# A change to a kernel

A Trainium2 kernel in Tile. Each change is traced through the code before it is run; then its result is given, and at the end why.

## The inputs

From the reference program:

~~~python
kernel_name = 'mk_adaln_d2_jaxref_r8_28c836'
~~~

The reference program's inputs, by name, type and shape:

~~~text
L0_attn_x: float32 [8, 256, 128]
L0_attn_w_qkv: float32 [384, 128]
L0_attn_w_gated: float32 [128, 128]
L0_attn_w_proj: float32 [128, 128]
L0_attn_gn_weight: float32 [128]
L0_attn_gn_bias: float32 [128]
L0_ffn_Wg: float32 [128, 8]
L0_ffn_W1: float32 [8, 128, 512]
L0_ffn_b1: float32 [8, 512]
L0_ffn_W2: float32 [8, 512, 128]
L0_ffn_b2: float32 [8, 128]
L0_c: float32 [8, 128]
L0_wmod: float32 [128, 768]
L1_attn_Wq: float32 [128, 128]
L1_attn_Wk: float32 [128, 128]
L1_attn_Wv: float32 [128, 128]
L1_attn_Wo: float32 [128, 128]
L1_ffn_router_w: float32 [8, 128]
L1_ffn_router_b: float32 [8]
L1_ffn_gate_w: float32 [8, 512, 128]
L1_ffn_up_w: float32 [8, 512, 128]
L1_ffn_down_w: float32 [8, 128, 512]
L1_c: float32 [8, 128]
L1_wmod: float32 [128, 768]
~~~

## The kernel

This version passes the check below. Parts that the changes do not touch are left out, as marked.

~~~python
from contextlib import ExitStack
import numpy as np
import concourse.bass as bass
import concourse.tile as tile
from concourse import mybir
from concourse.masks import make_causal_mask, make_identity
from concourse._compat import with_exitstack
FP = mybir.dt.float32
BF = mybir.dt.bfloat16
I32 = mybir.dt.int32
U32 = mybir.dt.uint32
AF = mybir.ActivationFunctionType
ALU = mybir.AluOpType
AX = mybir.AxisListType
P = 128
B, T, C = 8, 256, 128
NH, HD = 16, 8
NE, FF = 8, 512
NFC = FF // P
G = 4
GT = B * T // G
NTL = GT // P
HG = 2
HT = HG * NTL
NB = (2 * G * NTL * P + NE * (P - 1)) // P
EARLY = -(-(2 * HT * P - NE * (P - 1)) // P)
NS = (2 * HT * P + NE * (P - 1)) // P
LATE = NB - EARLY
CHUNKS = [(j, min(j + 3, EARLY)) for j in range(0, EARLY, 3)]
# ... lines 30 to 33 left out
AHEAD = 16
# ... lines 35 to 48 left out
def kernel_body(
# ... lines 50 to 60 left out
    l1_wr: bass.AP,
    l1_br: bass.AP,
    l1_ew: bass.AP,
    l1_c: bass.AP,
    l1_wmod: bass.AP,
    rope: bass.AP,
    headcols: bass.AP,
    headdiag: bass.AP,
    headpairs: bass.AP,
    out: bass.AP,
):
    nc = tc.nc
    const = ctx.enter_context(tc.tile_pool(name="const", bufs=1))
    ew = ctx.enter_context(tc.tile_pool(name="ew", bufs=6))
    wk = ctx.enter_context(tc.tile_pool(name="wk", bufs=2))
    sm = ctx.enter_context(tc.tile_pool(name="sm", bufs=3))
    ps = ctx.enter_context(tc.tile_pool(name="ps", bufs=2, space=bass.MemoryType.PSUM))
    def load(name, src, tag=None):
        t = const.tile(list(src.shape), FP, tag=tag or name, name=name)
# ... lines 80 to 82 left out
    x_view = x_in.rearrange("(g t p) c -> g p t c", p=P, t=NTL)
    out_view = out.rearrange("(g t p) c -> g p t c", p=P, t=NTL)
    xg.append(load("x0", x_view[0]))
    c0_sb = load("c0", l0_c)
    wmod0_sb = load("wmod0", l0_wmod, "wmod")
    w0_sb = load("w0", l0_w)
    rope_sb = load("rope", rope)
    for g in range(1, G):
        xg.append(load(f"x{g}", x_view[g]))
    cols_sb = load("cols", headcols)
    diag_sb = load("diag", headdiag)
    pairs_sb = load("pairs", headpairs)
    gn_sb = load("gn", l0_gn)
    wg_sb = load("wg", l0_wg)
    b2_sb = load("b2", l0_b2)
    c1_sb = load("c1", l1_c)
    wmod1_sb = load("wmod1", l1_wmod, "wmod")
    w1a_sb = load("w1a", l1_w)
    wr_sb = load("wr", l1_wr)
    br_sb = const.tile([P, NE], FP, tag="br", name="br_sb")
# ... lines 103 to 108 stand in the diff
    nc.vector.tensor_copy(ident16, ident)
    cmask = const.tile([P, P], BF, tag="cmask", name="cmask")
    make_causal_mask(nc, cmask, mask_val=-1e30)
    tri = const.tile([P, P], FP, tag="tri", name="tri")
    nc.gpsimd.memset(tri, 1.0)
    nc.gpsimd.affine_select(
        out=tri, in_=tri, compare_op=ALU.is_ge, fill=0.0, base=0,
        pattern=[[1, P]], channel_multiplier=-1,
    )
    mhalf = const.tile([P, NTL], FP, tag="mhalf", name="mhalf")
    nc.gpsimd.memset(mhalf, -0.5)
    iota = const.tile([P, NE], FP, tag="iota", name="iota")
    nc.gpsimd.iota(iota, pattern=[[1, NE]], base=0, channel_multiplier=0,
                   allow_small_or_imprecise_dtypes=True)
    before16 = const.tile([P, P], BF, tag="before16", name="before16")
    upto = const.tile([P, NE, NE], FP, tag="upto", name="upto")
    marks = const.tile([P, 2, NE, HT], FP, tag="marks", name="marks")
    row16 = const.tile([P, P], BF, tag="row16", name="row16")
    block = const.tile([P, NB], FP, tag="block", name="block")
    token_row = const.tile([P, 1], FP, tag="token_row", name="token_row")
# ... lines 129 to 134 stand in the diff
        vtiles.append(vzt)
        vz.append(vzt[:, : 4 * P].rearrange("p (j c) -> p j c", j=4))
        vd.append(
            vzt.rearrange("p (j x) -> p j x", x=P + HD)[:, :, :P]
            .rearrange("p j (i m) -> p j i m", i=4)[:, :, :, :HD]
        )
    ones16 = const.tile([P, P], BF, tag="ones16", name="ones16")
    zmax, tag_no = [], [0]
    for u in range(2):
        zmax.append(const.tile([P, 4, 4, 32], BF, tag=f"zmax{u}", name=f"zmax{u}"))
    def bank(tag, name):
        return ps.tile([P, 512], FP, tag=tag, name=name, bufs=NSC if tag == "sc" else 8 - NSC)
    sides = []
    def tick():
        for side in list(sides):
            if next(side, True):
                sides.remove(side)
    def hop(step):
        for _ in range(PACE.get(step, 1)):
            yield
    def ticks(step):
        for _ in range(PACE.get(step, 1)):
            tick()
    def settle():
        while sides:
            tick()
    def blanks():
# ... lines 162 to 166 left out
        nc.gpsimd.affine_select(
            out=before16, in_=before16, compare_op=ALU.is_gt, fill=0.0, base=0,
            pattern=[[1, P]], channel_multiplier=-1,
        )
        nc.gpsimd.memset(upto, 1.0)
        nc.gpsimd.affine_select(
            out=upto, in_=upto, compare_op=ALU.is_ge, fill=0.0, base=0,
            pattern=[[1, NE], [-1, NE]], channel_multiplier=0,
        )
        for half in range(2):
            nc.gpsimd.iota(marks[:, half], pattern=[[0, NE], [P, HT]], base=P - 1 + half,
                           channel_multiplier=0, allow_small_or_imprecise_dtypes=True)
        nc.gpsimd.iota(row16, pattern=[[1, P]], base=0, channel_multiplier=0,
                       allow_small_or_imprecise_dtypes=True)
        nc.gpsimd.iota(block, pattern=[[1, NB]], base=0, channel_multiplier=0,
                       allow_small_or_imprecise_dtypes=True)
# ... lines 183 to 191 stand in the diff
            nc.gpsimd.memset(z, 0.0)
    made = {}
    def modulation(layer, c_sb, wmod_sb):
        sc = const.tile([P, B], FP, tag=f"sc{layer}", name=f"sc{layer}")
        nc.scalar.activation(sc, c_sb, AF.Silu)
        yield from hop("mod.silu")
        pm = bank("sc", f"pmod{layer}")
        pmv = pm[:, : 4 * B].rearrange("p (s b) -> p s b", s=4)
        for s in range(4):
            nc.tensor.matmul(pmv[:, s, :], lhsT=wmod_sb[:, s, :], rhs=sc, start=True, stop=True)
        mod = const.tile([P, 4, B], FP, tag=f"mod{layer}", name=f"mod{layer}")
# ... lines 203 to 205 left out
        gates = const.tile([P, B, 2, P], FP, tag=f"gates{layer}", name=f"gates{layer}")
        rows = const.tile([P, B, 2, P], FP, tag="rows", name=f"rows{layer}")
        made[layer] = (mod, gates, rows)
        for b in range(0, B, 2):
            yield from hop("mod.next")
            if b % 4 == 0:
                scb = wk.tile([P, 4, P], FP, tag="hm", name=f"scb{layer}_{b}")
                nc.vector.tensor_copy(scb, sc[:, b : b + 4].unsqueeze(2).to_broadcast([P, 4, P]))
                yield from hop("mod.scb")
            pg = bank("sc", f"pg{layer}_{b}")
# ... lines 216 to 223 left out
            nc.scalar.activation(size, pg, AF.Abs, scale=2.0)
            nc.vector.scalar_tensor_tensor(
                gates[:, b : b + 2].rearrange("p b s c -> p (b s c)"),
                size, 0.5, sign, ALU.max, ALU.mult,
            )
            yield from hop("mod.rows")
            pr = bank("sc", f"pr{layer}_{b}")
# ... lines 231 to 236 left out
            nc.scalar.copy(rows[:, b : b + 2, 0, :], prv[:, :, 0, :])
            nc.scalar.activation(rows[:, b : b + 2, 1, :], prv[:, :, 1, :], AF.Identity, bias=1.0)
    def transposed(key, tiles):
        pt = bank("sc", f"pt_{key}")
        for t, src in enumerate(tiles):
            nc.tensor.transpose(pt[:, t * P : (t + 1) * P], src, ident)
        return pt
    def inv_std(key, var, n):
        ve = sm.tile([P, n], FP, tag=f"ve{n}", name=f"ve_{key}")
        nc.vector.tensor_scalar(ve, var, EPS, None, ALU.add)
        rstd = sm.tile([P, n], FP, tag=f"rstd{n}", name=f"rstd_{key}")
# ... lines 248 to 262 stand in the diff
                nc.vector.tensor_scalar(
                    xn[:, t, :], xg[g][:, t, :], mv[:, t, 0:1], rstd[:, t : t + 1],
                    ALU.subtract, ALU.mult,
# ... lines 266 to 277 stand in the diff
        for n in range(2):
            b = 2 * g + n
            nc.scalar.activation(
                hT[:, n * T : (n + 1) * T], pt[:, n * T : (n + 1) * T], AF.Identity,
# ... lines 282 to 288 stand in the diff
        return p
    def by_token(name, hT, w):
        p = bank("sc", name)
        pv = p.rearrange("p (t c) -> p t c", t=NTL)
        for t in range(NTL):
            nc.tensor.matmul(
                pv[:, t, :], lhsT=hT[:, t * P : (t + 1) * P], rhs=w, start=True, stop=True
            )
        return pv
    def add_gated(key, g, gates, which, y, tmp=None, add=nc.gpsimd):
        if tmp is None:
            tmp = wk.tile([P, NTL, P], FP, tag="t3", name=f"res_{key}", bufs=1)
        for n in range(2):
            gt = gates[:, 2 * g + n, which, :].unsqueeze(1).to_broadcast([P, 2, P])
            nc.vector.tensor_tensor(
                tmp[:, 2 * n : 2 * n + 2, :], y[:, 2 * n : 2 * n + 2, :], gt, ALU.mult
            )
        add.tensor_tensor(xg[g], xg[g], tmp, ALU.add)
    def masked(name, src):
        nc.gpsimd.affine_select(
            out=src, in_=src, compare_op=ALU.is_ge, fill=0.0, base=0,
            pattern=[[0, 4], [1, P]], channel_multiplier=-1,
        )
    def placed(name, tag, src):
        z = wk.tile([P, 4, T], FP, tag=tag, name=name)
        for j in range(4):
            col = cols_sb[:, 0, j : j + 1]
            if j % 2 == 0:
                nc.scalar.activation(z[:, j, :], src, AF.Copy, scale=col)
            else:
                nc.gpsimd.tensor_scalar(z[:, j, :], src, col, 1.0, ALU.mult, ALU.mult)
# ... lines 320 to 323 left out
    routed, halfway = {}, {}
    def route(layer, half, ready, wr, bias):
        key = f"r{layer}_{half}"
        sh = [P, HT, NE]
        both = sm.tile([P, HT + 1, NE], BF, tag="both", name=f"both_{key}", bufs=2)
        nc.gpsimd.memset(both[:, HT, :], 0.0)
        lg = sm.tile(sh, FP, tag="lg", name=f"lg_{key}", bufs=2)
        mx = sm.tile(sh, FP, tag="mx", name=f"mx_{key}", bufs=2)
        mi = sm.tile(sh, U32, tag="mi", name=f"mi_{key}", bufs=2)
        for u in range(HG):
            g = HG * half + u
            while g not in ready:
                yield
            tiles = slice(u * NTL, (u + 1) * NTL)
            got = []
            hm = wk.tile([P, NTL, P], FP, tag="hm", name=f"hm_{key}_{u}")
            yield from modulated_norm(f"{key}_{u}", g, layer, SB, CB, got, hm)
            (hT,) = got
            p = bank("sc", f"plg_{key}_{u}")
            pv = p[:, : NTL * NE].rearrange("p (t e) -> p t e", t=NTL)
            for t in range(NTL):
# ... lines 345 to 351 stand in the diff
            if bias is None:
                nc.vector.tensor_copy(lg[:, tiles, :], pv)
            else:
                nc.vector.tensor_tensor(
                    lg[:, tiles, :], pv, bias.unsqueeze(1).to_broadcast([P, NTL, NE]), ALU.add
                )
# ... lines 358 to 364 stand in the diff
        for k in range(2):
            nc.vector.tensor_tensor(
                pick[:, k], iota.unsqueeze(1).to_broadcast(sh),
                at[:, k, :].unsqueeze(2).to_broadcast(sh), ALU.is_equal,
            )
        nc.vector.tensor_tensor(both[:, :HT, :], pick[:, 0], pick[:, 1], ALU.add)
# ... lines 371 to 377 stand in the diff
        for t in range(HT):
            nc.tensor.matmul(
                pc[:, t + 1 :, :], lhsT=ones16,
# ... lines 381 to 391 stand in the diff
            base2 = sm.tile([P, NE], FP, tag="base2", name=f"base2_{key}", bufs=1)
            past = sm.tile([P, 3, NE], FP, tag="past", name=f"past_{key}", bufs=1)
            known = sm.tile([P, NS], FP, tag="known", name=f"known_{key}", bufs=1)
            halfway[layer] = (left, base2, past, known)
        else:
# ... lines 397 to 403 stand in the diff
            nc.vector.tensor_tensor(total, count, left, ALU.add)
            count = total
        nc.vector.tensor_tensor(
            big, count.unsqueeze(2).to_broadcast([P, NE, HT]), marks[:, half], ALU.is_gt
        )
        need = sm.tile([P, NE], FP, tag="need", name=f"need_{key}", bufs=2)
        nc.vector.tensor_reduce(need, big, AX.X, ALU.add)
        nc.vector.tensor_tensor(big, upto, need.unsqueeze(1).to_broadcast([P, NE, NE]), ALU.mult)
        ends = sm.tile([P, NE], FP, tag="ends", name=f"ends_{key}", bufs=2)
        nc.vector.tensor_reduce(ends, big, AX.X, ALU.add)
# ... lines 414 to 420 stand in the diff
            all_full = ends[:, NE - 1 : NE]
            nc.vector.tensor_tensor(step, iota, ends, ALU.subtract)
            nc.vector.tensor_scalar(step, step, all_full, float(P), ALU.add, ALU.mult)
            nc.vector.scalar_tensor_tensor(
                over, need.unsqueeze(1).to_broadcast(sh), float(P), pos[:, :HT, :],
                ALU.mult, ALU.is_le,
            )
            nc.vector.tensor_tensor(
                over, over, step.unsqueeze(1).to_broadcast(sh), ALU.mult
            )
            nc.vector.scalar_tensor_tensor(
                at_slot, first.unsqueeze(1).to_broadcast(sh), float(P), pos[:, :HT, :],
                ALU.mult, ALU.add,
            )
        else:
            nc.vector.tensor_tensor(step, first, iota, ALU.subtract)
            nc.vector.tensor_scalar(step, step, float(NE - 1), float(P), ALU.add, ALU.mult)
            nc.vector.tensor_tensor(
                over, pos[:, :HT, :], left.unsqueeze(1).to_broadcast(sh), ALU.add
            )
            nc.vector.scalar_tensor_tensor(
                over, over, float(P), step.unsqueeze(1).to_broadcast(sh), ALU.is_ge, ALU.mult
            )
            nc.vector.tensor_tensor(
                at_slot, pos[:, :HT, :], base2.unsqueeze(1).to_broadcast(sh), ALU.add
            )
        nc.vector.tensor_tensor(at_slot, at_slot, over, ALU.add)
        mine = wk.tile([P, 2, HT, NE], FP, tag="mine", name=f"mine_{key}", bufs=1)
        nc.vector.tensor_tensor(
            mine, pick, at_slot.unsqueeze(1).to_broadcast([P, 2, HT, NE]), ALU.mult
        )
        slot_f = sm.tile([P, 2, HT], FP, tag="slf", name=f"slf_{key}", bufs=2)
        nc.vector.tensor_reduce(slot_f, mine, AX.X, ALU.add)
        slot = sm.tile([P, 2, HT], I32, tag="slot", name=f"slot_{key}")
        nc.vector.tensor_copy(slot, slot_f)
        row = sm.tile([P, 2, HT], I32, tag="row", name=f"row_{key}", bufs=2)
        nc.vector.tensor_tensor(row, slot, low_bits, ALU.bitwise_and)
        part = sm.tile([P, 2, 2, HT], FP, tag="part", name=f"part_{key}")
# ... lines 459 to 465 stand in the diff
        if half == 0:
            nc.vector.tensor_scalar(behind[:, 0, :], ends, token_row[:, 0:1], None, ALU.is_le)
            nc.vector.tensor_reduce(ex_f, behind[:, 0, :], AX.X, ALU.add)
            nc.vector.tensor_copy(ex, ex_f)
        else:
            nc.vector.tensor_tensor(past[:, 2, :], past[:, 2, :], ends, ALU.add)
            nc.vector.tensor_scalar(behind, past, token_row[:, 0:1], None, ALU.is_le)
# ... lines 473 to 479 stand in the diff
        )[..., :n_blocks]
        nc.vector.tensor_tensor(
            owner[:, 1],
            block[:, lo : lo + n_blocks].unsqueeze(1).unsqueeze(1).to_broadcast(per),
            part[:, 0].unsqueeze(3).to_broadcast(per), ALU.is_equal,
        )
        nc.vector.tensor_scalar(owner[:, 0], owner[:, 1], token_row[:, 0:1], None, ALU.mult)
# ... lines 487 to 493 stand in the diff
                for k in range(2):
                    hot = sm.tile([P, P], BF, tag="hot", name=f"hot_{key}_{k}_{t}", bufs=4)
                    nc.vector.tensor_scalar(
                        hot, row16, part[:, 1, k, t : t + 1], None, ALU.is_equal
                    )
                    hots.append(hot)
            if t == 2:
                pown = bank("sc", f"pown_{key}")[:, : 2 * n_blocks].rearrange(
                    "p (i j) -> p i j", i=2
                )
            if t >= 2:
                for k in range(2):
                    nc.tensor.matmul(
                        pown, lhsT=hots[2 * (t - 2) + k], rhs=owner[:, :, k, t - 2, :],
# ... lines 508 to 522 stand in the diff
            nc.vector.tensor_copy(past[:, 0, :], ends)
            nc.vector.tensor_scalar(past[:, 1, :], iota, all_full, 1.0, ALU.add, ALU.add)
# ... lines 525 to 539 stand in the diff
        j = gathered.get(layer, 0)
        q = CHUNK_OF[j]
        t = j - CHUNKS[q][0]
        if t == 0:
            raw[layer, q] = wk.tile(
                [P, NTL, P], FP, tag="xr", name=f"xr_{layer}_{q}", bufs=AHEAD // NTL
            )
        half = int(j >= EARLY)
        token = routed[layer, half][4]
        col = j - half * EARLY
        gathered[layer] = j + 1
        nc.gpsimd.indirect_dma_start(
            out=raw[layer, q][:, t, :], out_offset=None,
            in_=xs[: HT * P, :] if half == 0 else xs[:, :],
# ... lines 554 to 564 stand in the diff
            a, b = CHUNKS[q]
            while gathered[layer] < b:
                if known_rows(layer, gathered[layer]):
                    gather(layer)
                else:
                    tick()
            n = b - a
            key = f"{layer}_{q}"
            xr = raw[layer, q]
            pt = transposed(f"s{key}", [xr[:, t, :] for t in range(n)])
            xT = wk.tile([P, NTL, P], FP, tag="t2", name=f"xT_{key}")
            nc.scalar.copy(xT[:, :n, :].rearrange("p t c -> p (t c)"), pt[:, : n * P])
            return xT
        full = []
        def matrices(j):
            ex = routed[layer, int(j >= EARLY)][3]
            src = blob[bass.ds(
                nc.sync.value_load(ex[j : j + 1, 0:1], min_val=0, max_val=NE - 1), 1
# ... lines 583 to 587 left out
            nc.sync.dma_start(out=we[:, : 2 * FF], in_=src[:, : 2 * FF])
            wd = wk.tile([P, FF], FP, tag="a", name=f"wd_{layer}_{j}", bufs=8)
            nc.sync.dma_start(out=wd, in_=src[:, 2 * FF :])
            return we, wd
        def leave(j, w2, h, yr):
            py = bank("sc", f"py_{layer}_{j}")[:, :P]
            for fc in range(NFC):
                nc.tensor.matmul(
                    py, lhsT=h[:, fc, :], rhs=w2[:, fc * C : (fc + 1) * C],
                    start=(fc == 0), stop=(fc == NFC - 1),
# ... lines 598 to 651 stand in the diff
            if at < HT:
                if t == 0:
                    accs.append(wk.tile([P, NTL, P], FP, tag="y0", name=f"acc_{key}_{u}"))
                yk = wk.tile([P, 2, P], FP, tag="yk", name=f"yk_{key}_{at}", bufs=4)
                yks[at] = yk
                for k in range(2):
                    nc.gpsimd.indirect_dma_start(
                        out=yk[:, k, :], out_offset=None,
                        in_=ys[: NS * P, :] if half == 0 else ys[:, :],
                        in_offset=bass.IndirectOffsetOnAxis(
                            ap=slot[:, k, at : at + 1], axis=0
# ... lines 663 to 672 stand in the diff
                            pw[:NE, j * P : (j + 1) * P], gw[:, 0, u * NTL + j, :], ident
                        )
                    gwT = wk.tile([P, GT], FP, tag="t3", name=f"gwT_{key}_{u}", bufs=1)[:NE, :]
                    nc.scalar.copy(gwT, pw[:NE, :])
                yk, acc = yks[at - 2], accs[u]
# ... lines 678 to 684 stand in the diff
                acc[:, t, :], yk[:, 1, :], w[:, 1, at - 2 : at - 1], acc[:, t, :],
                ALU.mult, ALU.add,
            )
# ... lines 688 to 700 stand in the diff
        t1 = wk.tile([P, 2, T], FP, tag="t1", name=f"{name}_1")
        t2 = wk.tile([P, 2, T], FP, tag="t2", name=f"{name}_2")
        for dst, wt, i in ((t1, w, tab), (t2, ws, tab + 1)):
            p = by_channel(f"p{name}{i}", wt, hT).rearrange("p (b t) -> p b t", b=2)
            nc.vector.tensor_tensor(
                dst, p, rope_sb[:, i, :].unsqueeze(1).to_broadcast([P, 2, T]), ALU.mult
            )
        r = wk.tile([P, GT], FP, tag=name[0] + "r", name=name)
        nc.gpsimd.tensor_tensor(r.rearrange("p (b t) -> p b t", b=2), t1, t2, ALU.add)
        return r
    def retention(groups, finished):
        grp, row = {}, {}
        rows = [(g, n) for g in groups for n in range(2)]
        def project(g):
# ... lines 715 to 717 left out
            (hT,) = got
            qr = rotated(f"q{key}", WQ, WQS, hT, 0)
            yield from hop("a0.q")
            kr = rotated(f"k{key}", WK, WKS, hT, 2)
            yield from hop("a0.k")
            v = wk.tile([P, NTL, P], FP, tag="v0", name=f"v_{key}")
            nc.scalar.copy(v, by_token(f"pv_{key}", hT, WV))
            y = wk.tile([P, 2, T], FP, tag="y0", name=f"y_{key}")
            S = wk.tile([P, 2, P], FP, tag="S", name=f"S_{key}")
            grp[g] = (hT, qr, kr, v, S, y)
            yield from hop("a0.v")
            pk = bank("sc", f"pk_{key}")
# ... lines 730 to 734 left out
            pS = bank("sc", f"pS_{key}")
# ... lines 736 to 744 left out
        def place(at):
# ... lines 746 to 749 left out
        def scores(at, c):
# ... lines 751 to 754 left out
            for i in range(4):
                part = slice(32 * i, 32 * i + 32)
                sc = bank("sc", f"rs_{g}_{n}_{c}_{i}").rearrange("p (j t) -> p j t", j=4)
                nc.tensor.matmul(
                    sc, lhsT=kr[part, t0 : t0 + P], rhs=z[part, :, c * P : (c + 1) * P],
# ... lines 760 to 773 left out
        def sums(at, c, as_):
# ... lines 775 to 783 left out
            for j in range(4):
                for i in range(4):
                    part = slice(32 * i, 32 * i + 32)
# ... lines 787 to 794 left out
        def normed(g, n):
            yield from hop("n.begin")
            key = f"a0_{g}"
            hT, y = grp[g][0], grp[g][5]
# ... lines 799 to 826 left out
            rstd = inv_std(f"gn{key}", pq[:, 0:2], 2)
# ... lines 828 to 845 left out
        for step, _ in enumerate(project(groups[0])):
# ... lines 847 to 849 left out
        for at, (g, n) in enumerate(rows):
# ... lines 851 to 868 left out
        for half in range(2):
# ... lines 870 to 884 left out
    class Attention:
# ... lines 886 to 933 left out
        def maxima(self, at, c, k):
            g, n = self.rows[at]
            row = self.row[at]
# ... lines 937 to 939 left out
            for i in range(4):
                sc = bank("sc", f"sm_{tag}_{i}").rearrange("p (j s) -> p j s", j=4)
                if k == c:
                    nc.tensor.matmul(
                        sc, lhsT=ident16, rhs=cmask.unsqueeze(1).to_broadcast([P, 4, P]),
# ... lines 945 to 948 left out
            for i in range(4):
                part = slice(32 * i, 32 * i + 32)
# ... lines 951 to 975 left out
                pt = ps.tile([P, 4, P], BF, tag="sc", name=f"pz_{g}_{n}_{c}", bufs=NSC)
# ... lines 977 to 984 left out
        def weights(self, at, c, k):
# ... lines 986 to 989 left out
            for i in range(4):
                part = slice(32 * i, 32 * i + 32)
                sc = bank("sc", f"se_{tag}_{i}").rearrange("p (j t) -> p j t", j=4)
# ... lines 993 to 995 left out
            for i in range(4):
                part = slice(32 * i, 32 * i + 32)
# ... lines 998 to 1008 left out
        def sums(self, at, c, k, es):
            g, n = self.rows[at]
            row = self.row[at]
# ... lines 1012 to 1067 left out
        def run(self):
            last = None
            rows = self.rows
            for at in range(len(rows)):
# ... lines 1072 to 1074 left out
                for r, (c, k) in enumerate(ROUNDS):
# ... lines 1076 to 1081 left out
                    ticks("att.maxima")
# ... lines 1083 to 1085 left out
                    if r == 0 and prep < len(rows):
                        self.place_k(prep)
                    if r == 1 and nxt < len(rows):
                        self.place_q(nxt)
                    ticks("att.sums")
            self.sums(*last)
    def hidden1(tag, we, xT):
        pg = bank("sc", f"pg_{tag}").rearrange("p (f t) -> p f t", f=NFC)
        pu = bank("sc", f"pu_{tag}").rearrange("p (f t) -> p f t", f=NFC)
        for i, p in enumerate((pg, pu)):
            for fc in range(NFC):
# ... lines 1097 to 1100 left out
        sg = wk.tile([P, NFC, P], FP, tag="t1", name=f"sg_{tag}")
        nc.scalar.activation(sg, pg, AF.Silu)
        h = wk.tile([P, NFC, P], FP, tag="hs", name=f"h_{tag}", bufs=3)
        nc.vector.tensor_tensor(h, pu, sg, ALU.mult)
        return h
    with tc.manual_schedule():
        sides.append(modulation(0, c0_sb, wmod0_sb))
        sides.append(blanks())
        kept, mixed, attended = set(), set(), set()
        def routing(half, *rest):
            yield from route(rest[0], half, *rest[1:])
            if half == 0:
                yield from begun(rest[0])
        for half in range(2):
            sides.append(routing(half, 0, kept, wg_sb, None))
        retention(range(G), kept.add)
        while 0 not in begin:
            tick()
        def later_modulation():
            while (0, 1) not in routed:
                yield
            yield from modulation(1, c1_sb, wmod1_sb)
# ... lines 1123 to 1133 stand in the diff
        while 1 not in begin:
# ... lines 1135 to 1142 stand in the diff
    p = np.arange(P)
    head, dim = p // HD, p % HD
    half = (dim // 2 * 2).astype(f)
    t = np.arange(T, dtype=f)
    inv_freq = (f(1.0) / f(10000.0) ** (half / f(HD))).astype(f)
    angle = (inv_freq[:, None] * t[None, :]).astype(np.float64)
    cos, sin = np.cos(angle), np.sin(angle)
    base = ((half + f(0.4) * f(HD)) / f(1.4 * HD)).astype(np.float64)
    power = (np.arange(T) - T // 2) / 512.0
    scale = base[:, None] ** power[None, :]
# ... lines 1153 to 1155 left out
    fq = scale * decay
    fk = HD**-0.5 / (scale * decay)
    rope = np.stack([cos * fq, sign * sin * fq, cos * fk, sign * sin * fk], axis=1).astype(f)
    place = (head[:, None] % 4 == np.arange(4)[None, :]).astype(np.float64)
    cols = np.stack([place, place * HD**-0.5], axis=1).astype(f)
    same = (head[:, None] == head[None, :]).astype(np.float64)
    diag = np.stack([same, same / HD], axis=1).astype(f)
    pairs = np.zeros((P, 2, 2, P))
    for c in range(P):
        at = 32 * (c // 32) + 16 * (c // HD % 2)
# ... lines 1166 to 1168 left out
def _laid_out(i):
    a = {k: np.asarray(v) for k, v in i.items()}
    pairs = np.arange(C) ^ 1
    wq, wk, wv = np.split(a["L0_attn_w_qkv"], 3, axis=0)
    l0_w = [wq.T, wq[pairs].T, wk.T, wk[pairs].T, wv.T, a["L0_attn_w_gated"].T, a["L0_attn_w_proj"].T]
    l1_w = [a[f"L1_attn_{n}"].T for n in ("Wq", "Wk", "Wv", "Wo")]
    def mods(w):
        return w.reshape(C, 6, C)[:, list(MOD_ORDER), :]
    return {
        "x_in": a["L0_attn_x"].reshape(B * T, C),
        "l0_w": np.stack(l0_w, axis=1),
        "l0_gn": np.stack([a["L0_attn_gn_weight"], a["L0_attn_gn_bias"]], axis=1),
        "l0_wg": a["L0_ffn_Wg"],
        "l0_ew": np.concatenate(
# ... lines 1183 to 1187 left out
            axis=2,
# ... lines 1189 to 1195 left out
        "l1_ew": np.concatenate(
# ... lines 1197 to 1201 left out
            axis=2,
# ... lines 1203 to 1207 left out
def kernel(**inputs):
# ... lines 1209 to 1212 left out
    for name, a in _laid_out(inputs).items():
        a = np.ascontiguousarray(a)
        arrays[f"in_{name}_dram"] = a
        args.append(
            nc.dram_tensor(
# ... lines 1218 to 1220 left out
    args.append(nc.dram_tensor("out_0_dram", (B * T, C), FP, kind="ExternalOutput").ap())
# ... lines 1222 to 1225 left out
~~~

## The check

Each version is built for the chip and then run in the instruction-level simulator with its race detector on. The run must end, and the outputs must be finite and agree with the reference within bounds. A version can fail by a data race, a semaphore race, a deadlock, NaN or inf, wrong values, a read of memory that it has not written, or a refusal by the build. The simulator fills memory that was never written with NaN and refuses most reads of bytes that still belong to an earlier tile. Tile gives a tile its slot at its first write; tiles of one tag take their slots in the order in which the code first writes them, while other ready work may be reordered; a deadlock over slots is found when the kernel is built. The race detector takes semaphore waits and drains, with what follows from them, as order. Queue order serves between TensorE's matmuls and transposes, except in the row-tile case below; on another engine it does not order a compute instruction's write after an earlier compute instruction's read, whatever the distance. It also counts as data races, when nothing orders them, two engines on one PSUM bank and 32-partition quadrant, reads included; two matmuls from different row tiles of one tiling mode into one bank and quadrant; and two Pool instructions in which different Q7 cores both read or both write the same 16 partitions, the cores being counted from each operand's start partition. A wait on an engine's compute instruction covers its earlier compute instructions. Most reads of SBUF or PSUM bytes last written under another tensor's name are refused, padding included.

## Change 1, to the kernel above

~~~diff
--- before.py
+++ after.py
@@ -103,6 +103,7 @@
     nc.sync.dma_start(out=br_sb, in_=l1_br.partition_broadcast(P))
     xs = tc.dram_tile([G * GT, C], FP, name="xs")
     ys = tc.dram_tile([NB * P, C], FP, name="ys")
+    yt = tc.dram_tile([NB * P + 2 * G * GT, C], FP, name="yt")
     ident = const.tile([P, P], FP, tag="ident", name="ident")
     make_identity(nc, ident)
     ident16 = const.tile([P, P], BF, tag="ident16", name="ident16")
@@ -129,6 +130,8 @@
     token_tile = const.tile([P, 2, 2, HT], FP, tag="token_tile", name="token_tile")
     low_bits = const.tile([P, 2, HT], I32, tag="low_bits", name="low_bits")
     seven = const.tile([P, 1], I32, tag="seven", name="seven")
+    slot_no = const.tile([P, NB], FP, tag="slot_no", name="slot_no")
+    token_bits = const.tile([P, LATE], I32, tag="token_bits", name="token_bits")
     vz, vd, vtiles = [], [], []
     for t in range(NTL):
         vzt = const.tile([P, 4 * (P + HD)], FP, tag=f"vz{t}", name=f"vz{t}")
@@ -183,9 +186,13 @@
         nc.gpsimd.iota(token_row, pattern=[[0, 1]], base=0, channel_multiplier=1,
                        allow_small_or_imprecise_dtypes=True)
         for half in range(2):
-            nc.gpsimd.iota(token_tile[:, half], pattern=[[0, 2], [1, HT]], base=half * HT,
-                           channel_multiplier=0, allow_small_or_imprecise_dtypes=True)
+            nc.gpsimd.iota(token_tile[:, half], pattern=[[2 * HT, 2], [1, HT]],
+                           base=NB + half * HT, channel_multiplier=0,
+                           allow_small_or_imprecise_dtypes=True)
         nc.gpsimd.iota(low_bits, pattern=[[0, 2], [0, HT]], base=P - 1, channel_multiplier=0)
+        nc.gpsimd.iota(slot_no, pattern=[[P, NB]], base=0, channel_multiplier=1,
+                       allow_small_or_imprecise_dtypes=True)
+        nc.gpsimd.iota(token_bits, pattern=[[0, LATE]], base=2 * HT * P - 1, channel_multiplier=0)
         nc.gpsimd.iota(seven, pattern=[[0, 1]], base=NE - 1, channel_multiplier=0)
         yield from hop("blanks")
         for z in zmax:
@@ -248,15 +255,16 @@
         nc.gpsimd.tensor_tensor(rstd, ve, mhalf[:, :n], ALU.pow)
         return rstd
     def modulated_norm(key, g, layer, shift, scale, got, hm=None):
+        part = key[: 4 if key[0] == "r" else 2]
         st = sm.tile([P, NTL, 6], FP, tag="lnst", name=f"lnst_{key}", bufs=2)
         mv = sm.tile([P, NTL, 2], FP, tag="lnmv", name=f"lnmv_{key}")
         for t in range(NTL):
             nc.vector.bn_stats(st[:, t, :], xg[g][:, t, :])
-        yield from hop(f"{key[:2]}.stats")
+        yield from hop(f"{part}.stats")
         for t in range(NTL):
             nc.vector.bn_aggr(mv[:, t, :], st[:, t, :])
         rstd = inv_std(key, mv[:, :, 1], NTL)
-        yield from hop(f"{key[:2]}.rstd")
+        yield from hop(f"{part}.rstd")
         xn = wk.tile([P, NTL, P], FP, tag="xn", name=f"xn_{key}")
         for n in range(2):
             for t in (2 * n, 2 * n + 1):
@@ -266,12 +274,12 @@
                 )
             if hm is not None:
                 b, rows = 2 * g + n, made[layer][2]
-                part = hm[:, 2 * n : 2 * n + 2, :]
+                rows_n = hm[:, 2 * n : 2 * n + 2, :]
                 sc, sh = (rows[:, b, i, :].unsqueeze(1).to_broadcast([P, 2, P]) for i in (1, 0))
-                nc.gpsimd.tensor_tensor(part, xn[:, 2 * n : 2 * n + 2, :], sc, ALU.mult)
-                nc.gpsimd.tensor_tensor(part, part, sh, ALU.add)
-            yield from hop(f"{key[:2]}.xn")
-        yield from hop(f"{key[:2]}.turn")
+                nc.gpsimd.tensor_tensor(rows_n, xn[:, 2 * n : 2 * n + 2, :], sc, ALU.mult)
+                nc.gpsimd.tensor_tensor(rows_n, rows_n, sh, ALU.add)
+            yield from hop(f"{part}.xn")
+        yield from hop(f"{part}.turn")
         pt = transposed(key, [xn[:, t, :] for t in range(NTL)])
         hT = wk.tile([P, GT], FP, tag="hT", name=f"hT_{key}", bufs=3)
         mod = made[layer][0]
@@ -282,7 +290,7 @@
                 bias=mod[:, shift, b : b + 1], scale=mod[:, scale, b : b + 1],
             )
         got.append(hT)
-        yield from hop(f"{key[:2]}.hT")
+        yield from hop(f"{part}.hT")
     def by_channel(name, w, hT):
         p = bank("sc", name)
         nc.tensor.matmul(p, lhsT=w, rhs=hT, start=True, stop=True)
@@ -345,7 +353,7 @@
                 nc.tensor.matmul(
                     pv[:, t, :], lhsT=hT[:, t * P : (t + 1) * P], rhs=wr, start=True, stop=True
                 )
-            yield from hop(f"r{layer}.logits")
+            yield from hop(f"{key}.logits")
             nc.scalar.dma_start(
                 out=xs.rearrange("(g t p) c -> g p t c", p=P, t=NTL)[g], in_=hm
             )
@@ -358,7 +366,7 @@
             for t in range(u * NTL, (u + 1) * NTL):
                 nc.vector.max(mx[:, t, :], lg[:, t, :])
                 nc.vector.max_index(mi[:, t, :], mx[:, t, :], lg[:, t, :])
-            yield from hop(f"r{layer}.top")
+            yield from hop(f"{key}.top")
         at = sm.tile([P, 2, HT], FP, tag="at", name=f"at_{key}", bufs=2)
         nc.vector.tensor_copy(at, mi[:, :, 0:2].rearrange("p t k -> p k t"))
         pick = wk.tile([P, 2, HT, NE], FP, tag="pick", name=f"pick_{key}")
@@ -371,7 +379,7 @@
         w = sm.tile([P, 4, HT], FP, tag="w2", name=f"w2_{key}")
         d, e = w[:, 2, :], w[:, 3, :]
         nc.vector.tensor_tensor(d, mx[:, :, 1], mx[:, :, 0], ALU.subtract)
-        yield from hop(f"r{layer}.both")
+        yield from hop(f"{key}.both")
         nc.scalar.activation(e, d, AF.Exp)
         pc = bank("sc", f"pc_{key}")[:, : (HT + 1) * NE].rearrange("p (t e) -> p t e", e=NE)
         nc.tensor.matmul(pc, lhsT=before16, rhs=both, start=True, stop=False, skip_group_check=True)
@@ -381,11 +389,11 @@
                 rhs=both[:, t, :].unsqueeze(1).to_broadcast([P, HT - t, NE]),
                 start=False, stop=(t == HT - 1), skip_group_check=True,
             )
-        yield from hop(f"r{layer}.count")
+        yield from hop(f"{key}.count")
         nc.vector.tensor_scalar(d, e, 1.0, None, ALU.add)
         nc.vector.reciprocal(w[:, 0, :], d)
         nc.vector.tensor_tensor(w[:, 1, :], e, w[:, 0, :], ALU.mult)
-        pos = sm.tile([P, HT + 1, NE], FP, tag="pos", name=f"pos_{key}", bufs=2)
+        pos = sm.tile([P, HT + 1, NE], FP, tag="pos", name=f"pos_{key}", bufs=1)
         nc.vector.tensor_copy(pos, pc)
         if half == 0:
             left = sm.tile([P, NE], FP, tag="left", name=f"left_{key}", bufs=1)
@@ -397,7 +405,7 @@
             while layer not in halfway:
                 yield
             left, base2, past, known = halfway[layer]
-        big = sm.tile([P, NE, NE], FP, tag="big", name=f"big_{key}", bufs=2)
+        big = sm.tile([P, NE, NE], FP, tag="big", name=f"big_{key}", bufs=1)
         count = pos[:, HT, :]
         if half == 1:
             total = sm.tile([P, NE], FP, tag="total", name=f"total_{key}", bufs=1)
@@ -414,7 +422,7 @@
         first = sm.tile([P, NE], FP, tag="first", name=f"first_{key}", bufs=2)
         nc.vector.tensor_tensor(first, ends, need, ALU.subtract)
         step = sm.tile([P, NE], FP, tag="step", name=f"step_{key}", bufs=2)
-        yield from hop(f"r{layer}.ends")
+        yield from hop(f"{key}.ends")
         at_slot = sm.tile(sh, FP, tag="lg", name=f"as_{key}", bufs=2)
         over = sm.tile(sh, FP, tag="over", name=f"over_{key}", bufs=1)
         if half == 0:
@@ -459,7 +467,7 @@
         nc.vector.tensor_copy(part[:, 1], row)
         nc.vector.tensor_tensor(part[:, 0], slot_f, part[:, 1], ALU.subtract)
         nc.vector.tensor_scalar(part[:, 0], part[:, 0], 1.0 / P, None, ALU.mult)
-        yield from hop(f"r{layer}.part")
+        yield from hop(f"{key}.part")
         ex = sm.tile([P, 1], I32, tag="ex", name=f"ex_{key}")
         ex_f = sm.tile([P, 1], FP, tag="exf", name=f"exf_{key}", bufs=1)
         behind = sm.tile([P, 3, NE], FP, tag="behind", name=f"behind_{key}", bufs=1)
@@ -473,7 +481,7 @@
             nc.vector.tensor_reduce(ex_f, behind, AX.XY, ALU.add)
             nc.vector.tensor_scalar(ex, ex_f, float(3 * NE - 1), None, ALU.min)
             nc.vector.tensor_tensor(ex, ex, seven, ALU.bitwise_and)
-        lo, n_blocks = ((0, NS), (EARLY, LATE))[half]
+        lo, n_blocks, fills = ((0, NS, EARLY), (EARLY, LATE, LATE))[half]
         per = [P, 2, HT, n_blocks]
         owner = wk.tile(
             [P, 2, 2, HT, LATE], BF, tag="owner", name=f"owner_{key}", bufs=1
@@ -487,7 +495,7 @@
         nc.vector.tensor_tensor(
             owner[:, 1], owner[:, 1], token_tile[:, half].unsqueeze(3).to_broadcast(per), ALU.mult
         )
-        yield from hop(f"r{layer}.owner")
+        yield from hop(f"{key}.owner")
         hots = []
         for t in range(HT + 2):
             if t < HT:
@@ -508,15 +516,32 @@
                         start=(t == 2 and k == 0), stop=(t == HT + 1 and k == 1),
                     )
             if t % 2 == 1:
-                yield from hop(f"r{layer}.hot")
-        token = sm.tile([P, LATE], I32, tag="token", name=f"token_{key}")
+                yield from hop(f"{key}.hot")
+        token = sm.tile([P, LATE], I32, tag="token", name=f"token_{key}", bufs=2)[:, :fills]
+        place = None
         low = sm.tile([P, LATE], FP, tag="low", name=f"low_{key}", bufs=1)[:, :n_blocks]
-        nc.vector.tensor_copy(low, pown[:, 0, :])
         if half == 0:
+            nc.vector.tensor_copy(low, pown[:, 0, :])
             nc.vector.scalar_tensor_tensor(
                 known, pown[:, 1, :], float(P), low, ALU.mult, ALU.add
             )
-            nc.vector.tensor_copy(token[:, :EARLY], known[:, :EARLY])
+        else:
+            n = NS - EARLY
+            nc.vector.tensor_tensor(low[:, :n], pown[:, 0, :n], known[:, EARLY:], ALU.add)
+            nc.vector.tensor_copy(low[:, n:], pown[:, 0, n:])
+            nc.vector.scalar_tensor_tensor(
+                low, pown[:, 1, :], float(P), low, ALU.mult, ALU.add
+            )
+        who = sm.tile([P, LATE], FP, tag="who", name=f"who_{key}", bufs=1)[:, :fills]
+        nc.vector.tensor_tensor(
+            who, (known, low)[half][:, :fills], slot_no[:, lo : lo + fills], ALU.max
+        )
+        if layer == 1:
+            place = sm.tile([P, LATE], I32, tag="place", name=f"place_{key}", bufs=2)[:, :fills]
+            nc.vector.tensor_copy(place, who)
+        nc.vector.tensor_scalar(token, who, float(-NB * P), None, ALU.add)
+        nc.vector.tensor_tensor(token, token, token_bits[:, :fills], ALU.bitwise_and)
+        if half == 0:
             nc.vector.scalar_tensor_tensor(left, need, -float(P), pos[:, HT, :], ALU.mult, ALU.add)
             nc.vector.tensor_scalar(base2, iota, all_full, float(P), ALU.add, ALU.mult)
             nc.vector.tensor_tensor(base2, base2, left, ALU.add)
@@ -525,15 +550,10 @@
             nc.vector.tensor_scalar(
                 past[:, 2, :], all_full.to_broadcast([P, NE]), float(NE), None, ALU.add
             )
-        else:
-            n = NS - EARLY
-            nc.vector.tensor_tensor(low[:, :n], low[:, :n], known[:, EARLY:], ALU.add)
-            nc.vector.scalar_tensor_tensor(
-                token, pown[:, 1, :], float(P), low, ALU.mult, ALU.add
-            )
-        yield from hop(f"r{layer}.token")
-        routed[layer, half] = (slot, w, pick, ex, token)
+        yield from hop(f"{key}.token")
+        routed[layer, half] = (slot, w, pick, ex, token, place)
     raw, begin, gathered = {}, set(), {}
+    written, read = [], []
     def known_rows(layer, j):
         return (layer, int(j >= EARLY)) in routed
     def gather(layer):
@@ -554,11 +574,12 @@
             in_offset=bass.IndirectOffsetOnAxis(ap=token[:, col : col + 1], axis=0),
         )
     def begun(layer):
-        for j in range(EARLY):
+        while gathered.get(layer, 0) < EARLY:
             gather(layer)
-            if j == CHUNKS[0][1] - 1:
+            if gathered[layer] == CHUNKS[0][1]:
                 begin.add(layer)
             yield from hop("begun")
+    paced = const.tile([1, 1], FP, tag="paced", name="paced")
     def experts(layer, blob, hidden, half_left):
         ys_view = ys.rearrange("(j p) c -> p j c", p=P)
         def turn(q):
@@ -598,54 +619,114 @@
                 )
             a, b = CHUNKS[CHUNK_OF[j]]
             nc.vector.tensor_copy(yr[:, j - a, :], py)
-            if j == b - 1:
+            if layer == 1:
+                full.append((j, j + 1, yr[:, j - a : j - a + 1, :]))
+            elif j == b - 1:
                 full.append((a, b, yr))
+        def scatter(j, yr):
+            half = int(j >= EARLY)
+            col = j - half * EARLY
+            nc.gpsimd.tensor_copy(paced, yr[0:1, 0, 0:1])
+            inst = nc.gpsimd.indirect_dma_start(
+                out=yt[:, :],
+                out_offset=bass.IndirectOffsetOnAxis(
+                    ap=routed[layer, half][5][:, col : col + 1], axis=0
+                ),
+                in_=yr[:, 0, :], in_offset=None,
+            )
+            for other in written:
+                tc.declare_no_dep(inst.ins, other, reason="no two slots share a row")
+            written.append(inst.ins)
+            if j >= NS:
+                for other in read:
+                    tc.declare_no_dep(inst.ins, other, reason="rows of the other half")
         def store():
             for a, b, yr in full:
+                if layer == 1:
+                    scatter(a, yr)
+                    if b == NS:
+                        half_left()
+                    continue
                 nc.scalar.dma_start(out=ys_view[:, a:b, :], in_=yr[:, : b - a, :])
                 if b == NS:
                     half_left()
             full.clear()
         xT = {0: turn(0)}
         hiddens = []
-        def onward(j):
+        def onward(j, h):
             b = gathered[layer]
             if b < NB and known_rows(layer, b) and CHUNK_OF[b] < CHUNK_OF[j] + AHEAD // NTL:
+                nc.gpsimd.tensor_copy(paced, h[0:1, NFC - 1, 0:1])
                 gather(layer)
         for j in range(NB):
             q = CHUNK_OF[j]
             a, b = CHUNKS[q]
-            onward(j)
             if j == a:
                 yr = wk.tile([P, NTL, P], FP, tag="yr", name=f"yr_{layer}_{q}")
             we, w2 = matrices(j)
             h = hidden(f"{layer}_{j}", we, xT[q][:, j - a, :])
-            ticks(f"e{layer}.hidden")
+            stage = f"e{layer}_{(j >= EARLY) + (j >= NS)}"
+            if gathered[layer] < j + 2 * NTL:
+                onward(j, h)
+            ticks(f"{stage}.hidden")
             store()
             if len(hiddens) == PACE.get(f"e{layer}.behind", 1):
                 leave(*hiddens.pop(0))
-            onward(j)
-            ticks(f"e{layer}.leave")
+            onward(j, h)
+            ticks(f"{stage}.leave")
             if j == min(a + 2, b - 1) and q + 1 < len(CHUNKS):
                 xT[q + 1] = turn(q + 1)
             hiddens.append((j, w2, h, yr))
         for more in hiddens:
             leave(*more)
         store()
-    def combined(layer, half, finished, add=nc.gpsimd):
-        key = f"c{layer}_{half}"
-        slot, w, pick, _, _ = routed[layer, half]
-        yield from hop(f"c{layer}.begin")
-        gates = made[layer][1]
-        if layer == 0:
-            gw = wk.tile([P, 2, HT, NE], FP, tag="mine", name=f"gw_{key}", bufs=1)
-            for k in range(2):
-                nc.vector.tensor_tensor(
-                    gw[:, k], pick[:, k], w[:, k, :].unsqueeze(2).to_broadcast([P, HT, NE]),
-                    ALU.mult,
-                )
-            nc.vector.tensor_tensor(gw[:, 0], gw[:, 0], gw[:, 1], ALU.add)
-            yield from hop("c0.gw")
+    def summed(half, finished, add=nc.gpsimd):
+        key = f"c1_{half}"
+        w = routed[1, half][1]
+        yt_view = yt[NB * P :, :].rearrange("(k t p) c -> p k t c", k=2, p=P)
+        yield from hop(f"{key}.begin")
+        yks = {}
+        for at in range(HT + 3):
+            if at < HT:
+                yk = wk.tile([P, 2, P], FP, tag="yk", name=f"yk_{key}_{at}", bufs=4)
+                inst = nc.sync.dma_start(out=yk, in_=yt_view[:, :, half * HT + at, :])
+                yks[at] = yk
+                if half == 0:
+                    for other in written[NS:]:
+                        tc.declare_no_dep(inst.ins, other, reason="rows of the other half")
+                    read.append(inst.ins)
+                yield from hop(f"{key}.load")
+            if at < 3:
+                continue
+            u, t = divmod(at - 3, NTL)
+            if t == 0:
+                acc = wk.tile([P, NTL, P], FP, tag="y0", name=f"acc_{key}_{u}")
+            yk = yks[at - 3]
+            nc.scalar.activation(
+                acc[:, t, :], yk[:, 0, :], AF.Copy, scale=w[:, 0, at - 3 : at - 2]
+            )
+            nc.vector.scalar_tensor_tensor(
+                acc[:, t, :], yk[:, 1, :], w[:, 1, at - 3 : at - 2], acc[:, t, :],
+                ALU.mult, ALU.add,
+            )
+            yield from hop(f"{key}.scale")
+            if t == NTL - 1:
+                g = HG * half + u
+                add_gated(f"{key}_{u}", g, made[1][1], 1, acc, acc, add)
+                yield from hop(f"{key}.out")
+                finished(g)
+    def combined(half, finished):
+        key = f"c0_{half}"
+        slot, w, pick, _, _, _ = routed[0, half]
+        yield from hop(f"{key}.begin")
+        gates = made[0][1]
+        gw = wk.tile([P, 2, HT, NE], FP, tag="mine", name=f"gw_{key}", bufs=1)
+        for k in range(2):
+            nc.vector.tensor_tensor(
+                gw[:, k], pick[:, k], w[:, k, :].unsqueeze(2).to_broadcast([P, HT, NE]), ALU.mult
+            )
+        nc.vector.tensor_tensor(gw[:, 0], gw[:, 0], gw[:, 1], ALU.add)
+        yield from hop(f"{key}.gw")
         yks, accs = {}, []
         for at in range(HT + 2):
             u, t = divmod(at, NTL)
@@ -663,10 +744,10 @@
                         ),
                     )
                     if k == 0:
-                        yield from hop(f"c{layer}.gather")
+                        yield from hop(f"{key}.gather")
             if at >= 2:
                 u, t = divmod(at - 2, NTL)
-                if layer == 0 and t == NTL - 2:
+                if t == NTL - 2:
                     pw = bank("sc", f"pw_{key}_{u}")
                     for j in range(NTL):
                         nc.tensor.transpose(
@@ -678,7 +759,7 @@
                 nc.scalar.activation(
                     acc[:, t, :], yk[:, 0, :], AF.Copy, scale=w[:, 0, at - 2 : at - 1]
                 )
-            yield from hop(f"c{layer}.scale")
+            yield from hop(f"{key}.scale")
             if at < 2:
                 continue
             nc.vector.scalar_tensor_tensor(
@@ -688,13 +769,10 @@
             if t < NTL - 1:
                 continue
             g = HG * half + u
-            if layer == 0:
-                pb = by_token(f"pb_{key}_{u}", gwT, b2_sb)
-                yield from hop("c0.b2")
-                nc.vector.tensor_tensor(acc, acc, pb, ALU.add)
-            add_gated(f"{key}_{u}", g, gates, 1, acc, acc, add)
-            if layer == 1:
-                yield from hop("c1.out")
+            pb = by_token(f"pb_{key}_{u}", gwT, b2_sb)
+            yield from hop(f"{key}.b2")
+            nc.vector.tensor_tensor(acc, acc, pb, ALU.add)
+            add_gated(f"{key}_{u}", g, gates, 1, acc, acc)
             finished(g)
     WQ, WQS, WK, WKS, WV, WG, WP = (w0_sb[:, i, :] for i in range(7))
     def rotated(name, w, ws, hT, tab):
@@ -1123,11 +1201,11 @@
         sides.append(later_modulation())
         attn = Attention(range(G), mixed, attended.add)
         def prepared():
-            sides.append(combined(0, 0, mixed.add))
+            sides.append(combined(0, mixed.add))
             sides.append(attn.opening())
         experts(0, l0_ew, hidden0, prepared)
         settle()
-        sides.append(combined(0, 1, mixed.add))
+        sides.append(combined(1, mixed.add))
         for half in range(2):
             sides.append(routing(half, 1, attended, wr_sb, br_sb))
         attn.run()
@@ -1135,8 +1213,8 @@
             tick()
         def leaves(queue):
             return lambda g: queue.dma_start(out=out_view[g], in_=xg[g])
-        experts(1, l1_ew, hidden1, lambda: sides.append(combined(1, 0, leaves(nc.scalar))))
-        sides.append(combined(1, 1, leaves(nc.sync), nc.vector))
+        experts(1, l1_ew, hidden1, lambda: sides.append(summed(0, leaves(nc.scalar))))
+        sides.append(summed(1, leaves(nc.sync), nc.vector))
         settle()
 def _constants():
     f = np.float32
~~~

### Trace

1. The diff, in order:
   - `yt` DRAM tile [NB*P + 2*G*GT, C] is added.
   - `slot_no` and `token_bits` constants and their Pool iotas are added, and `token_tile` gets a new base and step.
   - Pace keys change to `r{layer}_{half}`, and `part` becomes a string in `modulated_norm`.
   - Tags `pos` and `big` go to bufs=1 and `token` goes to bufs=2.
   - `who` and `place` tiles are added, and the token arithmetic is rewritten.
   - `begun` loops on `gathered`, and a `paced` [1,1] tile is added.
   - Layer 1 stores through `scatter` into `yt`, with `declare_no_dep`.
   - `onward` moves after `hidden` and gains a pacing copy.
   - `summed` replaces the layer 1 `combined`.

2. Constants: HT = 8. NB = (4096+1016)//128 = 39. EARLY = ceil(1032/128) = 9. NS = 3064//128 = 23. LATE = 30. So `yt` has 4992 + 4096 = 9088 rows.

3. Does a slot learn the right row? `token_tile[:, half]` holds 39 + 8*half + 16k + t, from 39 to 70. These values and `token_row` (0 to 127) are exact in the BF16 `owner`. Then pown[1]*128 + pown[0] = 4992 + 2048k + 1024*half + 128t + p. `yt_view` splits `yt[NB * P :, :]` as (k t p), with t = 16, so the row is 4992 + 2048k + 128t + p. The two agree for k=1, half=1, t=7, p=127: 9087, the last row.

4. What of empty rows? They carry 0 in `known` or `low`, and `ALU.max` with `slot_no` = 128j + p (0 to 4991) gives each its own dump row. No destination lies below 4992, so real rows win the max. For half 0 the slices are `known[:, :9]` and `slot_no[:, 0:9]`; for half 1 they are `low[:, :30]` and `slot_no[:, 9:39]`. Shapes match.

5. Does the token mask stay in bounds? `who` - 4992 is 2048k + token for a real row, and `& 2047` leaves the token. A dump row gives a negative int32, masked to 0..2047. Half 0 gathers from `xs[: HT * P]`, 1024 rows, so a dump row there could exceed it. Half 0 counts full blocks only (`marks` base P-1, `is_gt`); the full blocks number at least 1032/128 rounded up = 9, and the partial remainders are moved behind them by `over`. Slots 0 to 8 are therefore always full, and their tokens are below 1024. Half 1 gathers from all 2048 rows.

6. Half 1's sum: `low[:, :14] = pown[:,0,:14] + known[:, 9:]`, the remaining 16 columns are copied, and then pown[1]*128 is added. A row is owned by one half, so the other term is 0. Each VectorE instruction has one PSUM input, and `low` columns 0 to 29 are all written before use. The bitwise_and has int32 on all three operands, which the raw-bit mode in the Trainium skill's VectorE operand page treats exactly.

7. Can `pos` with bufs=1 deadlock the two routing generators? Half 0's last read of `pos` is `left, need, -float(P), pos[:, HT, :]`, after the hot hops. Half 1 writes its `pos` and, with no yield between once `halfway` is set, reads `left` in `total`. That read already needs half 0's `left` written earlier in code order, and that write is the last `pos` read. The single slot therefore asks nothing more of the order than `left` did. One exception is `while layer not in halfway`, but `halfway` is set by half 0 right after its own `pos` copy, long before half 1 arrives.

8. Do the new pace keys alter that order? The pace table is in lines left out, and a missing key defaults to 1. At 1, half 0 needs about 18 ticks from its second group to its token segment and half 1 needs about 10 from group 3 to its `pos`. A gap of 8 ticks between groups 1 and 3 suffices; the retention lines deciding it are left out. No printed line shows a shorter gap. `big` is written and reduced within one segment, so its slot is free at each yield.

9. `token` bufs=2: layer 1's first token tile takes layer 0's first slot. `routing(half, 1, ...)` is appended after `experts(0, ...)` returns, when all 39 gathers have been traced. `place` has two tiles, for layer 1 alone, in two slots.

10. Gathering ahead: `xr` has 16/4 = 4 slots. `onward` permits chunks up to q+3 while chunk q has already been transposed by `turn(q)`. Chunk q+4 is never started before chunk q's readers. `turn` fetches whatever `onward` skipped. `paced` is written by one Pool core and never read; its sources `h[0:1, 3, 0:1]` and `yr[0:1, 0, 0:1]` are SBUF, written earlier.

11. Scatters: for j = 0, 1, ..., 38, `full` gets (j, j+1, one-block slice), and `store` on the next trip, or the closing `store()` after the loop, sends it. `yr` has two slots; with a short lag chunk q's scatters are traced before chunk q+2's first leave. `b == NS` holds at j=22, where `summed(0)` is appended after scatter 22.

12. Is `declare_no_dep` true? Scatter against scatter: each (k, token) sits in one slot and dump rows are distinct, so no address repeats. `summed(0)` reads rows of tokens 0 to 1023. Half 0 fills at most 23 blocks, so slots 23 to 38 hold only half 1 rows or dump rows. `written[NS:]` is exactly those. Waiving the order in both directions (`read` too) drops no real conflict. Loads keep their dependencies on scatters 0 to 22, and half 1's loads keep theirs on all. A detector counting the whole `yt[:, :]` pattern instead of the rows would object; the Trainium skill does not say.

13. Are all rows read in `yt` written? All 39 blocks scatter, covering all 4096 pairs, so no NaN rows remain. `yk` has four slots: at=3 loads tile 3 and consumes tile 0, at=4 reuses its slot. `summed(0)` takes about 19 ticks at default pace against some 32 left in `experts`, so the two halves do not interleave over `yk`; the actual paces are left out.

14. Space: new tiles add roughly 0.7 KiB per partition, and the removed `pos`, `big` and `token` buffers return nearly as much. The total cannot be formed, but growth is tiny. Tuple lengths follow: `routed` has six items, with indices 3, 4 and 5 used consistently, and `combined` unpacks six.

15. Forecast: no certain fault was found. The riskiest new access is the unordered scatter into `yt` beside the half 0 loads, closed by the distinct rows from `ALU.max` with `slot_no` and by half 0 ending before slot NS. The residual doubt is a data race over the whole-tile pattern, then a slot deadlock from changed pacing. A pass is expected.

Verdict before the run: it passes the check (chance of passing: 72 in 100).

### Result

The version passed the check.

## Why change 1 passed

A near version deadlocked:

~~~text
DeadlockException: Deadlock detected!
Tile xr_1_10_7076 (needed by I-7079, InstDMACopy from kernel.py::571) is waiting for a slot of tag 'xr' of pool 'wk' (bufs=4); all of that tag's slots are held by xr_1_9_6894, yk_c1_0_0_7014, yk_c1_0_1_7031, yk_c1_0_2_7062.
If the tiles on a line above must be live at the same time, raise bufs= for their tag or give some of them another tag.
  line 1301, in kernel: with tile.TileContext(nc) as tc:
~~~

From that version to this one:

~~~diff
--- before.py
+++ after.py
@@ -686,27 +686,26 @@
         yt_view = yt[NB * P :, :].rearrange("(k t p) c -> p k t c", k=2, p=P)
         yield from hop(f"{key}.begin")
-        units, accs = [], []
-        for at in range(HT // 2):
-            yk = wk.tile([P, 2, 2, P], FP, tag="xr", name=f"yk_{key}_{at}", bufs=AHEAD // NTL)
-            t = half * HT + 2 * at
-            for k in range(2):
-                inst = nc.sync.dma_start(out=yk[:, k], in_=yt_view[:, k, t : t + 2, :])
+        yks = {}
+        for at in range(HT + 3):
+            if at < HT:
+                yk = wk.tile([P, 2, P], FP, tag="yk", name=f"yk_{key}_{at}", bufs=4)
+                inst = nc.sync.dma_start(out=yk, in_=yt_view[:, :, half * HT + at, :])
+                yks[at] = yk
                 if half == 0:
                     for other in written[NS:]:
                         tc.declare_no_dep(inst.ins, other, reason="rows of the other half")
                     read.append(inst.ins)
-            units.append(yk)
-            yield from hop(f"{key}.load")
-        yield from hop(f"{key}.loaded")
-        for at in range(HT):
-            u, t = divmod(at, NTL)
+                yield from hop(f"{key}.load")
+            if at < 3:
+                continue
+            u, t = divmod(at - 3, NTL)
             if t == 0:
                 acc = wk.tile([P, NTL, P], FP, tag="y0", name=f"acc_{key}_{u}")
-            yk = units[at // 2]
+            yk = yks[at - 3]
             nc.scalar.activation(
-                acc[:, t, :], yk[:, 0, at % 2, :], AF.Copy, scale=w[:, 0, at : at + 1]
+                acc[:, t, :], yk[:, 0, :], AF.Copy, scale=w[:, 0, at - 3 : at - 2]
             )
             nc.vector.scalar_tensor_tensor(
-                acc[:, t, :], yk[:, 1, at % 2, :], w[:, 1, at : at + 1], acc[:, t, :],
+                acc[:, t, :], yk[:, 1, :], w[:, 1, at - 3 : at - 2], acc[:, t, :],
                 ALU.mult, ALU.add,
             )
~~~

The place most easily broken is the load side of `summed(0, ...)`, which is appended while `experts(1, ...)` still gathers and still needs `xr` slots.

In the near version the loads took `tag="xr"`. Its message shows the result: `xr_1_10_7076` waits for a slot, and the four are held by `xr_1_9_6894` and three loads, `yk_c1_0_0_7014`, `yk_c1_0_1_7031` and `yk_c1_0_2_7062`. The near version traces the loads of all four `yk` tiles, then `yield from hop(f"{key}.loaded")`, before its first reader. Likely cycle: half 0's loads depend on the scatters of slots below NS, and their slots come free only after readers traced later, while the gather of chunk 10 was traced ahead of those readers. The message names the holders, not the rest of the cycle.

In the passing version the loads use `tag="yk"` with `bufs=4`, so no load competes with a gather. The loop reads tile `at - 3` in the trip that loads tile `at`; at=4 is the first load to reuse a slot of this loop's own tiles, and tile 0's readers were traced at at=3. The rule is the language's: tiles of one tag share `bufs` slots, first written in code order; the message confirms the sharing.

The trace in hindsight. Step 13 decided it: "`yk` has four slots: at=3 loads tile 3 and consumes tile 0, at=4 reuses its slot". Step 10 covered `xr`, without remarking that a shared tag was the danger. Step 7 holds: half 0's last read of `pos` is in the write of `left`, after the hot hops, and half 1's read of `left` already needs that write. Step 13's "some 32" is high: at default pace `leave` of block 22 comes in trip 23 and its `store` in trip 24, which leaves 1 + 14 * 2 = 29 ticks, still more than 19. Steps 8 and 13 rested on left-out paces, and step 14 on a total that could not be formed. The pass settles step 12's doubt over the whole `yt[:, :]` pattern and step 14's space for the simulator and build; the chip was not run.

To carry over. When a side generator's loads run beside a gather stream, check that their tiles do not share the stream's tag, and that each reused slot's readers are traced before the load that reuses it.
